# A change to a kernel

A Trainium2 kernel in raw Bass. Each change is traced through the code before it is run; then its result is given, and at the end why.

## The inputs

From the reference program:

~~~python
kernel_name = 'mk_gnn_resnorm_d4_gnn_r8_8b0f88'
~~~

The reference program's inputs, by name, type and shape:

~~~text
x: float32 [12500, 32]
src: int32 [212500]
dst: int32 [212500]
edge_attr_3: float32 [212500, 3]
L0_gnn_W1: float32 [32, 64]
L0_gnn_b1: float32 [64]
L0_gnn_W2: float32 [64, 64]
L0_gnn_b2: float32 [64]
L0_gnn_W3: float32 [64, 64]
L0_gnn_b3: float32 [64]
L0_gnn_W4: float32 [64, 32]
L0_gnn_b4: float32 [32]
L2_gnn_W1: float32 [64, 32, 32]
L2_gnn_R1: float32 [32, 32]
L2_gnn_b1: float32 [32]
L2_gnn_g1: float32 [32]
L2_gnn_be1: float32 [32]
L2_gnn_W2: float32 [64, 32, 32]
L2_gnn_R2: float32 [32, 32]
L2_gnn_b2: float32 [32]
L2_gnn_g2: float32 [32]
L2_gnn_be2: float32 [32]
L2_gnn_W3: float32 [64, 32, 32]
L2_gnn_R3: float32 [32, 32]
L2_gnn_b3: float32 [32]
L2_gnn_g3: float32 [32]
L2_gnn_be3: float32 [32]
L3_gnn_w: float32 [4, 32, 32]
L3_gnn_fc_w: float32 [1, 64]
L3_gnn_fc_b: float32 [1]
L3_gnn_bias: float32 [32]
~~~

## The kernel

This version passes the check below. Parts that the changes do not touch are left out, as marked.

~~~python
from contextlib import ExitStack
import concourse.bass as bass
from concourse import mybir
F32 = mybir.dt.float32
BF16 = mybir.dt.bfloat16
F16 = mybir.dt.float16
F8 = mybir.dt.float8e4
I32 = mybir.dt.int32
ALU = mybir.AluOpType
ACT = mybir.ActivationFunctionType
AX = mybir.AxisListType
DVE = mybir.EngineType.DVE
P = 128
N = 12500
C = 32
HID = 64
NT = -(-N // P)
NP = NT * P
# ... lines 19 to 21 left out
TW = 12
GW = 144
SUB = 4
SUBS = G // SUB
# ... lines 26 to 28 left out
RING = 4
TURNS = ET // (RING * G)
HALVES = RING * TURNS
WIN = P
BT = 7
BN = BT * P
QT = P // C
QUADS = (0, BT - QT)
BLOCKS = NT // BT
RCH = ET // P
LINEAR = ["gin1", "gin2", "gcn1", "gcn2"]
# ... lines 40 to 43 left out
PN = PAIR * KN
# ... lines 45 to 49 left out
NCH = 9
HIS = 11
# ... lines 52 to 55 left out
DENSE_NODES = {"gin1": 9800, "gin2": 8800, "gcn1": PAIRS * PN, "gcn2": PAIRS * PN}
UNIT = 2
UN = UNIT * PN
UNITS = {"gin1": DENSE_NODES["gin1"] // PN, "gin2": DENSE_NODES["gin2"] // UN, "gcn1": DENSE_NODES["gcn1"] // UN,
# ... lines 60 to 62 left out
PIECES = 6
# ... lines 64 to 69 left out
KS = 4
# ... lines 71 to 77 left out
SCAL = 2 * HEADS
# ... lines 79 to 97 left out
class Signal:
    WAY = ["close"]
    def __init__(self, sem, plan, lead=0, wide=None):
        self.sem, self.lead = sem, lead
        self.plans = {"close": plan, "wide": plan if wide is None else wide}
        self.bases = {}
        for way, events in self.plans.items():
            n, self.bases[way] = 0, {}
            for phase in events:
                self.bases[way][phase] = n
                n += events[phase]
    @property
    def plan(self):
        return self.plans[self.WAY[0]]
    def events(self, phase):
        return self.plan[phase]
    def done(self, phase, k):
        return k + (self.bases[self.WAY[0]][phase] + self.lead + 1)
def skipped(p, k, close):
    return ET - TILES if close and k == near_halves(p) - 1 else 0
def build(nc, x, src_tile, dst_tile, dst_base, half_base, src_row, dst_ext, attr_tile, gW1, gb1, gW2, gb2, gW3, gb3,
          gW4, gb4, sW, sR, sb_, sg, sbe, aw, fc_w, fc_b, abias, out):
    ctx = ExitStack()
    with ctx:
        def sb(name, shape, dt=F32):
            return ctx.enter_context(nc.sbuf_tensor(name, shape, dt))
        def sem(name):
            return ctx.enter_context(nc.semaphore(name))
        tab_h = nc.dram_tensor("tab_h", [NP, HID], F32).ap()
        tabs = {n: nc.dram_tensor(f"tab_{n}", [NP, C], F32).ap() for n in ("gcn1", "gcn2", "sp1", "sp2", "sp3")}
# ... lines 128 to 139 left out
        acc = big[:, 0:NP + WIN]
        rowch = big[:, :].rearrange("p (c e) -> p c e", c=SCAL)
        nodes = sb("nodes", [P, SCAL * ET])
# ... lines 143 to 146 left out
        tb = nodes[:, tb_at:tb_at + NT * C].rearrange("p (t c) -> p t c", c=C)
# ... lines 148 to 276 left out
        ident = sb("ident", [P, P])
        ident4 = sb("ident4", [P, C])
# ... lines 279 to 323 left out
        ps = ctx.enter_context(nc.psum_tensor("ps", [P, 8, 512], F32))
# ... lines 325 to 329 left out
        AGGREGATES = [p for p in PASSES if p != "collect"]
# ... lines 331 to 334 left out
        onehot_ready = Signal(sem("onehot_ready"), {**{p: near_halves(p) + 1 for p in LINEAR}, "apply": chunked},
                              wide={p: halves + (p in LINEAR) for p in AGGREGATES})
        sums_ready = Signal(sem("sums_ready"), {**near_subs, "apply": chunked * SUBS}, lead=RING * SUBS, wide=every)
        added = Signal(sem("added"), {p: SUB * near_subs[p] for p in LINEAR}, lead=2 * SUB,
                       wide={p: ET for p in AGGREGATES})
        u_ready = Signal(sem("u_ready"), {**made_u, "apply": chunked * SUBS}, lead=RING * SUBS, wide=made_u)
        ut_ps = Signal(sem("ut_ps"), {}, lead=2, wide={p: subs for p in SPLINE})
        ut_ready = Signal(sem("ut_ready"), {}, lead=2, wide={p: subs for p in SPLINE})
        z_ready = Signal(sem("z_ready"), {}, lead=4, wide={p: 2 * subs for p in SPLINE})
        y_ready = Signal(sem("y_ready"), {}, lead=4 * SUBS, wide={p: 2 * subs for p in SPLINE})
        msg_ready = Signal(sem("msg_ready"), {}, wide={p: 2 * subs for p in SPLINE})
        v_ready = Signal(sem("v_ready"), {p: ET for p in SPLINE}, lead=2 * G, wide={})
        mom_ps = Signal(sem("mom_ps"), {p: ET for p in SPLINE}, lead=8, wide={})
        mom_added = Signal(sem("mom_added"), {p: ET for p in SPLINE}, lead=8, wide={})
        mom_zero = Signal(sem("mom_zero"), {p: halves + 2 for p in SPLINE}, wide={})
        agg_ps = Signal(sem("agg_ps"), {p: halves + 1 for p in SPLINE}, lead=2, wide={})
        agg_added = Signal(sem("agg_added"), {**{p: halves + 1 for p in SPLINE}, "apply": chunked}, lead=2, wide={})
        lo_made = Signal(sem("lo_made"), {"gin1": KT // SUB}, wide={})
        code_made = Signal(sem("code_made"), {"gin1": KT}, wide={})
        built = Signal(sem("built"), {"gin1": KT}, lead=CODE_RING, wide={})
        evicted = Signal(sem("evicted"), {"gin1": KT // KSTEP}, lead=3, wide={})
        pair_used = Signal(sem("pair_used"), {"gin1": UNITS["gin1"]}, lead=2, wide={})
        piece_used = Signal(sem("piece_used"), {p: UNITS[p] * NCH for p in LINEAR[1:]}, lead=PIECES, wide={})
        unit_added = Signal(sem("unit_added"), UNITS, lead=4, wide={})
# ... lines 359 to 369 left out
        parts_ready = sem("parts_ready")
        acc_clear = sem("acc_clear")
        counts_out = [sem("counts_out0"), sem("counts_out1")]
        piece_in = [sem(f"piece_in{r}") for r in range(PIECES)]
        far_known = sem("far_known")
        close_made = sem("close_made")
        basis_made = Signal(sem("basis_made"), {p: halves for p in SPLINE}, wide={})
        hat_step = Signal(sem("hat_step"), {p: 3 * halves for p in SPLINE}, wide={})
# ... lines 378 to 384 left out
        scal_copied = Signal(sem("scal_copied"), {"collect": halves}, lead=RING)
# ... lines 386 to 392 left out
        bas_ready = Signal(sem("bas_ready"), {}, lead=2, wide={"gin1": halves})
# ... lines 394 to 414 left out
        NODE = ["gin1", "gin2", "gcn1", "gcn2", "sp1", "sp2", "sp3", "apply"]
        HIDDEN = ["gin1", "gin2"]
        hid_ps = Signal(sem("hid_ps"), {p: BLOCKS for p in HIDDEN})
        hid_ready = Signal(sem("hid_ready"), {p: BLOCKS for p in HIDDEN}, lead=2)
        fm_ps = Signal(sem("fm_ps"), {"gin1": BLOCKS})
        out_ps = Signal(sem("out_ps"), {p: BLOCKS for p in NODE}, lead=2)
        out_done = Signal(sem("out_done"), {p: BLOCKS for p in NODE}, lead=4)
# ... lines 422 to 430 stand in the diff
        from_pe = sem("from_pe")
        to_act = sem("to_act")
        from_act = sem("from_act")
        cstaged = Signal(sem("cstaged"), {}, wide={"rows": SCAL, "tiles": HEADS})
        cturn_ps = Signal(sem("cturn_ps"), {}, lead=2, wide={"rows": SCAL, "tiles": HEADS})
        cturned = Signal(sem("cturned"), {}, lead=1, wide={"rows": SCAL, "tiles": HEADS})
        LEADS = {"pe": [sums_ready, ut_ps, z_ready, mom_ps, agg_ps, out_ps, turned_ps, proj_ps, cturn_ps],
                 "dve": [added, u_ready, y_ready, v_ready, mom_added, agg_added, bas_ready, out_done, proj_done,
                         unit_added],
                 "act": [ut_ready, hid_ready, fm_done, turned, cturned, scal_copied, evicted]}
        LEADS["pe"] += [built, piece_used, pair_used]
        def lead_in(eng, name):
            for s in LEADS[name]:
                eng.sem_inc(s.sem, s.lead)
        def two_ways(eng, rest, counters=()):
            eng.wait_ge(far_known, 1)
            is_far = eng.value_load(far_i[0:1, 0:1], min_val=0, max_val=1)
            before = [c[0] for c in counters]
# ... lines 449 to 451 left out
            for c, n in zip(counters, before):
                c[0] = n
            with eng.Else():
                Signal.WAY[0] = "wide"
                rest(False)
            Signal.WAY[0] = "close"
        def ring_uses(p, close, r):
            n = 0
            for q in PASSES[1 if close else 0:PASSES.index(p)]:
# ... lines 461 to 463 left out
        def pieces_before(p, r):
            return sum(len(range(r, UNITS[q] * NCH, PIECES)) for q in LINEAR[1:LINEAR.index(p)])
# ... lines 466 to 472 left out
        def subs_after(p, c):
            total, chunks = near_halves(p) * SUBS, (UNITS[p] - 1) * NCH
            first, last = (max(n - NCH, 0) * total // chunks for n in (c, c + 1))
# ... lines 476 to 478 left out
        def late_here(turn, at_, each):
            return [(q, n) for q in LATE for t, s, u, n in late_places(q)
                    if t == turn and at_ == (10 * s + 7 + 2 * u if each == 1 else 20 * s + 23 + 4 * u)]
        def late_before(turn, f):
            return sum((t, 10 * s + 7) < (turn, f) for q in LATE for t, s, u, n in late_places(q))
# ... lines 484 to 486 left out
        def hold(eng, name, s, value):
            eng.wait_ge(s, value)
            if name == "pool":
                eng.sem_inc(asked_pool, 1)
# ... lines 491 to 532 left out
        def _(sp):
            sp.dma_start(xn[:, :, :], x.rearrange("(t p) c -> p t c", p=P)).then_inc(xload, 16)
            for dst, src in ((target.bitcast(I32), dst_tile), (first_target.bitcast(I32), dst_base.broadcast_to([P, ET])),
                             (base[:, :], dst_base)):
                sp.dma_start(dst, src).then_inc(xload, 16)
            def store_table(p):
                n = STORES.index(p)
                src = {"gin2": tb_h, "gcn1": tb, "gcn2": tb, "collect": tb_att}.get(p, xc[:, :, :])
                for q, (t0, t1) in enumerate(TABLE_PARTS):
                    sp.wait_ge(table_ready, PARTS * n + q + 1)
                    sp.dma_start(TABLE[p].rearrange("(t p) c -> p t c", p=P)[:, t0:t1, :],
                                 src[:, t0:t1, :]).then_inc(stored, 16)
# ... lines 545 to 569 left out
            def store_pairs():
                with sp.Fori(0, PAIRS // 2) as i:
                    for h in range(2):
                        j = 2 * i + h
                        sp.wait_ge(evicted.sem, evicted.done("gin1", STEPS * j + (STEPS - 1)))
                        sp.dma_start(counts_d[bass.ds(j, 1), :, :, :].rearrange("g c p n -> p (g c) n"),
                                     staged_out[:, h, :].rearrange("p (c n) -> p c n", c=NCH)).then_inc(counts_out[h], 16)
            def load_segments(q):
# ... lines 578 to 581 left out
                for dst, src in ((dst_row, dst_ext[1 + e0:1 + e0 + P * n]), (before_row, dst_ext[e0:e0 + P * n]),
                                 (after_row, dst_ext[2 + e0:2 + e0 + P * n]), (self_row, flat_src[e0:e0 + P * n])):
                    sp.dma_start(dst[:, 0:n].bitcast(I32), src.rearrange("(p e) -> p e", p=P)).then_inc(seg_in, 16)
            def load_rows(q, j):
                first, n, before = chunk_halves(q)
                k, m = first + j, before + j
# ... lines 588 to 602 left out
            def rest(close):
# ... lines 604 to 607 left out
                sp.wait_ge(counted, 1)
                sp.dma_start(cnt_d.unsqueeze(0), acc[C:C + 1, 0:NP]).then_inc(cnt_out, 16)
                sp.wait_ge(cnt_out, 16)
                sp.dma_start(cnt_rows[:, :], cnt_d.rearrange("(t p) -> t p", p=P)).then_inc(cnt_in, 16)
                for p in PASSES[1:-1]:
                    store_table(p)
                    if p == "sp1" and not close:
# ... lines 615 to 621 stand in the diff
                        collect_in_chunks()
                        continue
                    if p == "collect":
                        for dst, src in ((t1, dst_ext[1:1 + P * ET]), (pen_f, dst_ext[0:P * ET]),
                                         (pen_b, dst_ext[2:2 + P * ET])):
                            sp.dma_start(dst.bitcast(I32), src.rearrange("(p e) -> p e", p=P)).then_inc(seg_in, 16)
                        sp.dma_start(pen_self.bitcast(I32), src_row).then_inc(seg_in, 16)
                    if not close and p in SPLINE:
                        sp.wait_ge(proj_done.sem, proj_done.done(p, BLOCKS - 1))
                    if not close or p == "gin2":
                        index_loads(p, close)
                    if p == "gin2" and close:
                        sp.wait_ge(parts_ready, 2)
# ... lines 635 to 649 left out
        def _(pool):
            pool.memset(rw[:, :, :], 0.0).then_inc(rw_clear, 1)
            pool.memset(ones[:, :], 1.0).then_inc(consts, 1)
            pool.memset(ident[:, :], 0.0).then_inc(consts, 1)
# ... lines 654 to 656 left out
            pool.affine_select(out=ident[:, :], in_=ident[:, :], compare_op=ALU.not_equal, fill=1.0, base=0,
# ... lines 658 to 662 left out
            pool.memset(acc[:, :], 0.0).then_inc(consts, 1)
            single_src = src_row.rearrange("p e -> (p e)").rearrange("(e c) -> e c", c=1)
            single_dst = dst_ext.rearrange("(e c) -> e c", c=1)
            def rows_of_tiles(c0, c1):
                for c in range(c0, c1):
                    pool.indirect_dma_start(
                        out=dst_rows[:, c, :], out_offset=None, in_=single_dst,
                        in_offset=bass.IndirectOffsetOnAxis(ap=tile_edge[:, c:c + 1], axis=0),
                    ).then_inc(dst_rows_in, 16)
            def edges_of_chunk(q):
                to_src, to_dst = chunk_edges(q)
                for c in range(EARLY):
                    for to, single, at_ in ((to_src, single_src, first_edge), (to_dst, single_dst, first_ext)):
                        pool.indirect_dma_start(
                            out=to[:, c, :].bitcast(I32), out_offset=None, in_=single,
                            in_offset=bass.IndirectOffsetOnAxis(ap=at_[:, q * EARLY + c:q * EARLY + c + 1], axis=0),
# ... lines 679 to 685 left out
            def gathers(p, close=True):
                near, ring = close and p in UNITS, ring_of(p, close)
                turns, hpt = (near_halves(p) // RING if near else TURNS), RING
                if near and p != "gin1":
                    before = LINEAR[LINEAR.index(p) - 1]
                    for b in range(BLOCKS):
                        cols = slice(b * BN, (b + 1) * BN if b < BLOCKS - 1 else NP + WIN)
                        hold(pool, "pool", out_ps.sem, out_ps.done(before, b))
# ... lines 694 to 702 stand in the diff
                    hold(pool, "pool", ones_set, 1)
                def half(k, r, use, held):
                    if p in SPLINE:
                        hold(pool, "pool", u_ready.sem, u_ready.done(p, SUBS * (k - RING) + SUBS - 1))
                    elif p == "collect":
                        hold(pool, "pool", scal_copied.sem, scal_copied.done(p, k - RING))
# ... lines 709 to 714 left out
                    for t in range(G - last):
# ... lines 716 to 719 left out
                        pool.indirect_dma_start(
                            out=rows(p, r)[:, t, 0:ROW[p]], out_offset=None, in_=TABLE[p],
                            in_offset=bass.IndirectOffsetOnAxis(ap=place, axis=0),
# ... lines 723 to 733 left out
                if close and p == "gin2":
# ... lines 735 to 750 left out
        def _(pe):
# ... lines 752 to 826 left out
            def near_gin1(p):
# ... lines 828 to 845 left out
                def turn_late(q, n, k):
# ... lines 847 to 852 left out
                    nc.tensor.transpose(ps[:, 6, P:2 * P], part[:, n % EARLY, :], ident[:, :]).then_inc(late_turned_ps, 1)
                def turn_(turn, phase, k=None, y=0, i=0):
                    for x in range(2):
                        for e in range(STEPS):
# ... lines 857 to 863 left out
                            if turn == 0 and x == 1 and e == DENSE_FROM:
                                pe.wait_ge(parts_ready, 1)
# ... lines 866 to 871 left out
            def piece_product_by_columns(c, r, landed, bank):
# ... lines 873 to 875 left out
                for t in range(c * HIS, min((c + 1) * HIS, NT)):
                    got = piece(r)[:, :, (t - c * HIS) * PN:(t - c * HIS + 1) * PN]
# ... lines 878 to 884 left out
                last.then_inc(piece_used.sem, 1)
            def piece_product_by_quarters(c, r, landed, bank):
                hold(pe, "pe", piece_in[r], landed * 16)
                pe.sem_inc(asked_pe, 1)
                for t in range(c * HIS, min((c + 1) * HIS, NT)):
                    got = piece(r)[:, :, (t - c * HIS) * PN:(t - c * HIS + 1) * PN]
                    for q in range(3):
                        n = 3 * t + q
                        at_ = n % QT * C
                        to = ps[at_:at_ + C, bank, 0:UN].rearrange("p (g n) -> p g n", g=UNIT)
                        last = nc.tensor.matmul(to, parts3g[:, t, q * C:(q + 1) * C], got, start=(n < QT),
                                                stop=(n >= 3 * NT - QT))
                last.then_inc(piece_used.sem, 1)
            def near_pass(p):
                ring = ring_of(p, True)
                pe.wait_ge(parts_ready, LINEAR.index(p) + 1)
# ... lines 901 to 944 left out
            def half_sums(p, q):
                first, n, before = chunk_halves(q)
# ... lines 947 to 959 left out
            def turn_rows(q):
# ... lines 961 to 963 left out
                for c in range(SCAL):
                    before = SCAL * q + c - 3
# ... lines 966 to 983 left out
            def turn(name):
                proj = {"sp1": rw[:, 0, :], "sp2": rw[:, 1, :], "sp3": rw[:, 2, :], "collect": v8[:, :]}.get(name)
                with pe.Fori(0, BLOCKS // 2) as i:
                    for h in range(2):
                        b = 2 * i + h
                        hold(pe, "pe", tstaged.sem, tstaged.done(name, b))
                        pe.wait_ge(turned.sem, turned.done(name, b - 2))
                        if proj is None:
                            for j in range(BT):
                                last = nc.tensor.transpose(flat(2 * h, BN, C)[:, j * P:(j + 1) * P],
                                                           stn[:, h, j, :], ident[:, :])
                        else:
                            for q, j in enumerate(QUADS):
                                last = nc.tensor.transpose(ps[:, 2 * h, q * P:(q + 1) * P],
                                                           stn[:, h, j:j + QT, :].rearrange("p t c -> p (t c)"),
                                                           ident[:, :])
                        last.then_inc(turned_ps.sem, 1)
                    if proj is not None:
                        for h in range(2):
                            b, w = 2 * i + h, proj.shape[-1] // QT
                            hold(pe, "pe", turned.sem, turned.done(name, b))
                            pe.wait_ge(proj_done.sem, proj_done.done(name, b - 2))
                            for q, j in enumerate(QUADS):
                                last = nc.tensor.matmul(ps[:, 4 + h, j * w:(j + QT) * w],
                                                        xt[:, h, q * P:(q + 1) * P], proj, start=True, stop=True)
                            last.then_inc(proj_ps.sem, 1)
            def sums_complete(eng, name, p, close):
                if p in added.plan:
                    hold(eng, name, added.sem, added.done(p, added.events(p) - 1))
                if close and p in UNITS:
# ... lines 1014 to 1016 left out
            def node_phase(p, close):
                sums_complete(pe, "pe", p, close)
                tile = (lambda m, b, j: acc[0:m, (b * BT + j) * P:(b * BT + j + 1) * P])
                block_halves = ((0, 512), (512, BN))
                def hidden_product(b):
# ... lines 1022 to 1024 left out
                    for c0, c1 in block_halves:
                        last = nc.tensor.matmul(flat(bank, BN, HID)[:, c0:c1], weight[0:kk, :],
                                                acc[0:kk, b * BN + c0:b * BN + c1], start=True, stop=True)
# ... lines 1028 to 1030 left out
                for b in range(BLOCKS):
# ... lines 1032 to 1038 left out
                    if p in HIDDEN and b + 1 < BLOCKS:
                        hidden_product(b + 1)
                    hold(pe, "pe", out_done.sem, out_done.done(p, b - 4))
                    if p == "gin1":
                        hold(pe, "pe", fm_done.sem, fm_done.done(p, b))
                    if p == "gin2":
                        hold(pe, "pe", hid_ready.sem, hid_ready.done(p, b))
                    for j in range(BT):
                        to = (lambda w: ps[:, 4 + b % 4, j * w:(j + 1) * w])
                        if p == "gin1":
                            last = nc.tensor.transpose(to(HID), tile(HID, b, j), ident[0:HID, 0:HID])
                        elif p == "gin2":
                            last = nc.tensor.matmul(to(C), hid[0:HID, b % 2, j * P:(j + 1) * P], w4[:, :], start=True, stop=True)
# ... lines 1052 to 1060 stand in the diff
            def col_sums():
                answer(lambda: nc.tensor.matmul(ps[:, 7, 0:C], ones[:, :], colsum[:, :], start=True, stop=True))
            def chunk_turns(name, n):
                with pe.Fori(0, n // 2) as i:
                    for h in range(2):
                        c = 2 * i + h
                        hold(pe, "pe", cstaged.sem, cstaged.done(name, c))
                        pe.wait_ge(cturned.sem, cturned.done(name, c - 1))
                        for r in range(RCH):
                            last = nc.tensor.transpose(flat(0, ET)[:, r * P:(r + 1) * P],
                                                       cst[h][:, r * P:(r + 1) * P], ident[:, :])
# ... lines 1072 to 1074 left out
            for b in range(BLOCKS):
                pe.wait_ge(turned.sem, turned.done("x", b - 2))
                for j in range(BT):
                    last = nc.tensor.transpose(flat(2 * (b % 2), BN, C)[:, j * P:(j + 1) * P], xn[:, b * BT + j, :],
                                               ident[:, :])
                last.then_inc(turned_ps.sem, 1)
            pe.wait_ge(turned.sem, turned.done("x", BLOCKS - 1))
# ... lines 1082 to 1089 left out
            for part, bank in ((chunk_code, 4), (next(iter(chunk_edges(0))), 5)):
                for c in range(EARLY):
                    last = nc.tensor.transpose(ps[:, bank, c * P:(c + 1) * P], part[:, c, :], ident[:, :])
                last.then_inc(grid_turned_ps, 1)
            answer(lambda: nc.tensor.transpose(ps[0:1, 7, 0:P], far[:, :], ident[:, :]))
            def rest(close):
                (near_gin1 if close else edge_pass)("gin1")
                if close:
                    pe.wait_ge(evicted.sem, evicted.done("gin1", KT // KSTEP - 1))
                else:
                    pe.wait_ge(grid_turned, 2)
                pe.wait_ge(loads, 16 * len(LOADS))
                node_phase("gin1", close)
                answer(lambda: nc.tensor.transpose(ps[:, 7, 0:NT], cnt_rows[:, :], ident[0:NT, 0:NT]))
# ... lines 1104 to 1110 stand in the diff
                    (moments if close else edge_pass)(p)
                    node_phase(p, close)
                    col_sums()
                    col_sums()
                turn("collect")
                if close:
                    for q in range(len(STARTS)):
# ... lines 1118 to 1121 left out
                else:
                    chunk_turns("rows", SCAL)
                    carries()
                    chunk_turns("tiles", HEADS)
# ... lines 1126 to 1129 left out
        def _(act):
# ... lines 1131 to 1141 left out
            def turn(name):
                with act.Fori(0, BLOCKS // 2) as i:
                    for h in range(2):
                        b = 2 * i + h
                        hold(act, "act", turned_ps.sem, turned_ps.done(name, b))
                        if name in PROJ:
                            hold(act, "act", proj_ps.sem, proj_ps.done(name, b - 2))
                            dst, src = xt[:, h, 0:len(QUADS) * P], ps[:, 2 * h, 0:len(QUADS) * P]
                        else:
                            dst, src = acc[0:C, bass.ds(b * BN, BN)], flat(2 * h, BN, C)
                        nc.scalar.activation(dst, src, ACT.Copy).then_inc(turned.sem, 1)
            def hidden(p):
                bias = {"gin1": b1c, "gin2": b3c}[p]
# ... lines 1155 to 1161 left out
                for b in range(BLOCKS):
                    if p == "gin1":
# ... lines 1164 to 1166 left out
                        nc.scalar.activation(acc[0:HID, b * BN:(b + 1) * BN], flat(2, BN, HID), ACT.Relu,
                                             bias=b2c[:, :]).then_inc(fm_done.sem, 1)
                    if b + 1 < BLOCKS:
# ... lines 1170 to 1177 left out
            def evict_counts():
                def turn_(turn):
                    for x in range(2):
                        out_ = staged_counts[:, x, 0:NT * PN].rearrange("p (m q w) -> p m q w", q=PAIR, w=KN)
                        for e in range(STEPS):
                            f = STEPS * x + e
                            ring = (2 * STEPS * turn + f) % 3
                            if (turn, x, e) == (0, 1, 0):
                                act.wait_ge(parts_ready, 1)
                            if e == 0:
                                hold(act, "act", counts_out[x], 16 * turn + 16)
                                hold(act, "act", pair_used.sem, pair_used.done("gin1", 2 * turn + (x - 2)))
                            act.wait_ge(built.sem, built.done("gin1", TURN_K * turn + (KSTEP * f + KSTEP - 1)))
                            nc.scalar.activation(out_[:, :, KSTEP * e:KSTEP * (e + 1), :],
                                                 ps[:, 2 * ring:2 * ring + KSTEP, 0:KC].rearrange("p q (m w) -> p m q w", w=KN),
                                                 ACT.Copy, saturate=False).then_inc(evicted.sem, 1)
# ... lines 1194 to 1202 stand in the diff
                with act.Fori(0, HALVES // 2) as i:
                    for h in range(2):
                        for s in range(SUBS):
                            g = SUBS * (2 * i + h) + s
                            hold(act, "act", ut_ps.sem, ut_ps.done(p, g))
                            act.wait_ge(z_ready.sem, z_ready.done(p, 2 * (g - 2) + 1))
                            nc.scalar.activation(ut[:, s % 2, :, :].rearrange("p t n -> p (t n)"), ps[:, s % 2, :],
# ... lines 1210 to 1230 left out
            def collect_in_chunks():
                def keep(k):
                    r, got = k % RING, []
# ... lines 1234 to 1236 left out
                    for q in range(len(STARTS)):
                        first, n, _ = chunk_halves(q)
                        if first <= k < first + n:
                            to = tile_of[q % 2][:, :, (k - first) * G:(k - first + 1) * G]
                            last = nc.scalar.activation(to, rows("collect", r)[:, :, C:L3ROW].rearrange("p t c -> p c t"), ACT.Copy)
# ... lines 1242 to 1261 left out
            def chunk_turns(name, n):
                with act.Fori(0, n // 2) as i:
                    for h in range(2):
# ... lines 1265 to 1267 left out
                        if name == "rows":
                            dst = big[:, bass.ds(c * ET, ET)]
                        else:
                            src = src.rearrange("p (r q) -> p r q", r=RCH)
                            dst = nodes[:, bass.ds(c * ET, ET)].rearrange("p (q r) -> p r q", r=RCH)
                        nc.scalar.activation(dst, src, ACT.Copy).then_inc(cturned.sem, 1)
# ... lines 1274 to 1280 left out
            for b in range(BLOCKS):
                act.wait_ge(turned_ps.sem, turned_ps.done("x", b))
                nc.scalar.activation(acc[0:C, b * BN:(b + 1) * BN], flat(2 * (b % 2), BN, C), ACT.Copy).then_inc(turned.sem, 1)
            act.wait_ge(rw_clear, 1)
            for dst, src in LOADS:
                act.dma_start(dst, src).then_inc(loads, 16)
# ... lines 1287 to 1291 left out
            def rest(close):
# ... lines 1293 to 1296 left out
                act.wait_ge(loads, 16 * len(LOADS))
                hidden("gin1")
                if close:
                    for h in range(2):
                        act.wait_ge(counts_out[h], 16 * (1 + PAIRS // 2))
                    load_counts("gin2")
                hidden("gin2")
# ... lines 1304 to 1312 stand in the diff
                    hold(act, "act", proj_ps.sem, proj_ps.done(p, BLOCKS - 1))
                    (clear_moments if close else copy_turned_rows)(p)
                    root(N)
                root(C)
                turn("collect")
                if close:
                    collect_in_chunks()
                else:
# ... lines 1321 to 1324 left out
                    chunk_turns("tiles", HEADS)
# ... lines 1326 to 1328 left out
        def _(dve):
# ... lines 1330 to 1335 left out
            def link(ins):
                count[0] += 1
                ins.then_inc(chain, 1)
                dve.wait_ge(chain, count[0])
            class TurnLink:
                def __init__(self, i, n):
                    self.i, self.n, self.k = i, n, 0
                def __call__(self, ins):
                    self.k += 1
                    assert self.k <= self.n
                    ins.then_inc(turn_chain, 1)
# ... lines 1347 to 1350 left out
            def ask_act(ins):
                to_act_n[0] += 1
                ins.then_inc(to_act, 1)
                dve.wait_ge(from_act, to_act_n[0])
            def ask_pe(ins):
                to_pe_n[0] += 1
                ins.then_inc(to_pe, 1)
# ... lines 1358 to 1362 left out
            def layer_norm():
                link(v.tensor_reduce(stat[:, :], yn, axis=AX.X, op=ALU.add))
# ... lines 1365 to 1370 left out
            def batch_norm(l):
# ... lines 1372 to 1376 left out
                for c in range(C):
                    ins = v.bn_stats(stats6[:, c, :], yn[:, 0:full, c])
# ... lines 1379 to 1395 left out
                for t0, t1 in TABLE_PARTS:
                    n = t1 - t0
                    link(v.tensor_tensor(yn[:, t0:t1, :], yn[:, t0:t1, :], over_groups(rstd[:, :], n), ALU.mult))
                    ins = v.tensor_tensor(xc[:, t0:t1, :], yn[:, t0:t1, :], over_groups(mean[:, :], n), ALU.add)
                    if l < 2:
                        ins.then_inc(table_ready, 1)
                    else:
                        link(ins)
            def turn(name):
                src = {"x": xn[:, :, :], "gin2": tb, "gcn1": tb, "collect": xn[:, :, :]}.get(name, xc[:, :, :])
                with dve.Fori(0, BLOCKS // 2) as i:
                    for h in range(2):
                        b = 2 * i + h
                        hold(dve, "dve", turned_ps.sem, turned_ps.done(name, b - 2))
                        v.tensor_copy(stn[:, h, :, :], src[:, bass.ds(b * BT, BT), :]).then_inc(tstaged.sem, 1)
                    if name in PROJ:
                        for h in range(2):
                            b = 2 * i + h
                            dve.wait_ge(proj_ps.sem, proj_ps.done(name, b))
                            if name == "collect":
                                got = ps[:, 4 + h, 0:BT * SCAL].rearrange("p (t c) -> p t c", c=SCAL)
                                ins = v.tensor_scalar(tb_att[:, bass.ds(b * BT, BT), C:L3ROW], got, 1.0, None, ALU.mult)
                            else:
                                got = ps[:, 4 + h, 0:BT * C].rearrange("p (t c) -> p t c", c=C)
                                bias = sbr[:, SPLINE.index(name), :].unsqueeze(1).broadcast_to([P, BT, C])
                                ins = v.tensor_tensor(rn[:, bass.ds(b * BT, BT), :], got, bias, ALU.add)
                            ins.then_inc(proj_done.sem, 1)
                if name in PROJ:
                    dve.wait_ge(proj_done.sem, proj_done.done(name, BLOCKS - 1))
                else:
                    dve.wait_ge(turned.sem, turned.done(name, BLOCKS - 1))
            def node_phase(p, close):
                if p in added.plan:
                    dve.wait_ge(added.sem, added.done(p, added.events(p) - 1))
                if close and p in UNITS:
# ... lines 1431 to 1435 left out
                for b in range(BLOCKS):
                    tiles = slice(b * BT, (b + 1) * BT)
                    hold(dve, "dve", out_ps.sem, out_ps.done(p, b))
                    w = HID if p == "gin1" else C
                    got = ps[:, 4 + b % 4, 0:BT * w].rearrange("p (t c) -> p t c", c=w)
                    if p == "gin1":
                        v.tensor_copy(tb_h[:, tiles, :], got).then_inc(out_done.sem, 1)
                    elif p == "gin2":
                        v.tensor_tensor(yn[:, tiles, :], got, b4r[:, :].unsqueeze(1).broadcast_to([P, BT, C]),
                                        ALU.add).then_inc(out_done.sem, 1)
                    elif p == "apply":
                        v.scalar_tensor_tensor(yn[:, tiles, :], got, 1.0 / HEADS,
                                               abr[:, :].unsqueeze(1).broadcast_to([P, BT, C]), ALU.mult,
# ... lines 1449 to 1458 stand in the diff
                        scale, dst = {"gcn1": (dinv2, tb), "gcn2": (dinv, yn)}.get(p, (rcnt, yn))
                        v.tensor_tensor(dst[:, tiles, :], got, over_features(scale[:, tiles], BT),
                                        ALU.mult).then_inc(out_done.sem, 1)
                dve.wait_ge(out_done.sem, out_done.done(p, BLOCKS - 1))
            def make_basis(tl, i, h):
                hold(dve, "dve", attr_in[h], (i + 1) * 16)
                hold(dve, "dve", bas_out[h], i * 16)
# ... lines 1466 to 1483 left out
            def one_hots_ahead(p, k, h, s):
                hold(dve, "dve", sums_ready.sem, sums_ready.done(p, SUBS * (k - 2) + s))
                tiles = slice(s * SUB, (s + 1) * SUB)
                ins = v.tensor_tensor(oh_rows[:, h, tiles, :], iota_f[:, 0:WIN].unsqueeze(1).broadcast_to([P, SUB, WIN]),
                                      loc[:, bass.ds(k * G + s * SUB, SUB)].unsqueeze(2).broadcast_to([P, SUB, WIN]),
                                      ALU.is_equal)
                if s == SUBS - 1:
                    ins.then_inc(onehot_ready.sem, 1)
            def add_windows(p, k, s, firsts):
                m, g = acc_rows(p), SUBS * k + s
                hold(dve, "dve", sums_ready.sem, sums_ready.done(p, g))
                for q in range(SUB):
                    window = acc[0:m, bass.ds(firsts[s * SUB + q], WIN)]
# ... lines 1497 to 1499 left out
            def weight_rows(p, k, h, r, s, close=False, uses=None):
                g, t0 = SUBS * k + s, s * SUB
                if close:
                    quarter_landed(dve, "dve", p, r, s, uses)
                if p == "apply":
                    hold(dve, "dve", sums_ready.sem, sums_ready.done(p, g - 2))
                    wts = tilech[:, 0:HEADS, bass.ds(k * G + t0, SUB)].rearrange("p h t -> p t h")
                else:
# ... lines 1508 to 1511 left out
                    wts = near_basis[:, h, t0:t0 + SUB, :] if close else bs[:, h, t0:t0 + SUB, 0:KS]
# ... lines 1513 to 1515 left out
            def messages(p, k, h, s, half, tl):
                u, t0 = 2 * (SUBS * k + s) + half, s * SUB + 2 * half
# ... lines 1518 to 1523 left out
                v.tensor_reduce(msg[:, s % 2, 2 * half:2 * half + 2, :],
                                zb[:, half, :, :, :].rearrange("p t k c -> p t c k"),
                                axis=AX.X, op=ALU.add).then_inc(msg_ready.sem, 1)
# ... lines 1527 to 1588 left out
            def code_one_hots(n, b):
                if b % SUB == 0:
                    hold(dve, "dve", built.sem, built.done("gin1", n - SUB - 1))
                    for q in range(SUB):
                        ins = v.tensor_scalar(lo_oh[:, (b // SUB) % 2, q, :], code_iota[:, 0:P],
                                              src_lo[:, bass.ds(n + q, 1)], None, ALU.is_equal)
                    ins.then_inc(lo_made.sem, 1)
# ... lines 1596 to 1598 left out
            def near_gin1(p):
                def add_pair(j, h, n_added):
                    dve.wait_ge(added.sem, added.done(p, n_added - 1))
                    hold(dve, "dve", pair_used.sem, pair_used.done(p, j))
                    to = acc[0:SPLIT1, bass.ds(j * PN, PN)]
                    v.tensor_tensor(to, to, ps[0:SPLIT1, 7, 256 * h:256 * h + PN], ALU.add).then_inc(unit_added.sem, 1)
                def turn_(turn, k=None, y=0):
                    if k is not None:
                        firsts = firsts_from(k * G + DENSE[p], G)
                    for b in range(TURN_K):
# ... lines 1609 to 1622 left out
                        if 0 <= s < SUBS and q < SUB:
                            if s % 2 == 0 and q == 0:
                                dve.wait_ge(unit_added.sem, unit_added.done(p, 2 * turn + (x - 2)))
# ... lines 1626 to 1635 left out
                def split_step(n):
# ... lines 1637 to 1645 left out
                    else:
                        link(v.tensor_tensor(lo, x_left, mid, ALU.subtract))
                        dve.sem_inc(parts_ready, 1)
# ... lines 1649 to 1653 left out
            def near_pass(p):
                def add_unit(u, n_added):
                    dve.wait_ge(added.sem, added.done(p, n_added - 1))
                    hold(dve, "dve", piece_used.sem, piece_used.done(p, NCH * u + (NCH - 1)))
                    to = acc[:, u * UN:(u + 1) * UN]
                    v.tensor_tensor(to, to, ps[:, u % 4, 0:UN], ALU.add).then_inc(unit_added.sem, 1)
                    dve.wait_ge(unit_added.sem, unit_added.done(p, u))
                dve.wait_ge(acc_clear, BLOCKS * LINEAR.index(p))
# ... lines 1662 to 1676 left out
            def split_rows(p):
# ... lines 1678 to 1687 left out
                dve.sem_inc(parts_ready, 1)
            def moments(p):
# ... lines 1690 to 1693 left out
                def basis_step(k, h, step):
# ... lines 1695 to 1697 left out
                    if step == 0:
                        a = all_attr[:, bass.ds(k * (3 * G), 3 * G)]
                        ins = v.scalar_tensor_tensor(flat_hat, a.unsqueeze(2).broadcast_to([P, 3 * G, KS]), 0.0,
                                                     iota_f[:, 0:KS].unsqueeze(1).broadcast_to([P, 3 * G, KS]),
                                                     ALU.max, ALU.subtract)
                    elif step == 1:
                        ins = v.scalar_tensor_tensor(flat_hat, flat_hat, -1.0, flat_hat, ALU.mult, ALU.min)
                    elif step == 2:
                        ins = v.tensor_scalar(flat_hat, flat_hat, 1.0, 0.0, ALU.add, ALU.max)
# ... lines 1707 to 1713 left out
                    ins.then_inc(hat_step.sem, 1)
# ... lines 1715 to 1723 left out
                def add_moments(k, h, t, at_):
# ... lines 1725 to 1728 left out
                    to = mom[:, h, :, bass.ds(at_, TW)]
                    got = moment_place(t).rearrange("p (k j) -> p k j", j=TW)
                    v.tensor_tensor(to, to, got, ALU.add).then_inc(mom_added.sem, 1)
                def add_aggregate(k, h):
# ... lines 1733 to 1735 left out
                    to = acc[0:C, bass.ds(first, GW)]
                    v.tensor_tensor(to, to, ps[0:C, 4 + h, 0:GW], ALU.add).then_inc(agg_added.sem, 1)
# ... lines 1738 to 1786 left out
            def half_sums(p, q):
                first, n, before = chunk_halves(q)
                def add_half(j, h, to_node):
# ... lines 1790 to 1792 left out
                    to = acc[:, bass.ds(to_node, GW)]
                    v.tensor_tensor(to, to, ps[:, 4 + h, 0:GW], ALU.add).then_inc(agg_added.sem, 1)
# ... lines 1795 to 1832 left out
            def scan_rows(chans, op0, op1, penalty, neutral, backward, local=t1, n=ET):
# ... lines 1834 to 1843 left out
                edge, dst = (P, carry[:, 0:P]) if backward else (0, carry[:, 1:P + 1])
# ... lines 1845 to 1877 left out
            def attention_chunk(q):
                n = SIZES[q]
                dst, before, after, selfs, own, dstf = (a[:, 0:n] for a in (dst_row, before_row, after_row, self_row,
# ... lines 1881 to 2032 left out
            def rest(close):
# ... lines 2034 to 2041 left out
                if close:
                    link(v.tensor_copy(code_iota, code_i))
                    cut_off("gin1", ALU.subtract)
                    dve.wait_ge(turned.sem, turned.done("x", BLOCKS - 1))
# ... lines 2046 to 2052 left out
                else:
                    dve.wait_ge(turned.sem, turned.done("x", BLOCKS - 1))
# ... lines 2055 to 2064 left out
                link(v.tensor_reduce(v8r[:, :], vtmp[:, :, :], axis=AX.X, op=ALU.add))
                link(v.memset(v8[:, :], 0.0))
                for q in range(QT):
                    link(v.tensor_copy(v8[q * C:(q + 1) * C, q * SCAL:(q + 1) * SCAL], v8r[q * C:(q + 1) * C, :]))
                dve.wait_ge(fm_done.sem, fm_done.done("gin1", BLOCKS - 1))
# ... lines 2070 to 2075 left out
                aggregate("gin2")
                node_phase("gin2", close)
                link(v.tensor_tensor(yn, yn, xn[:, :, :], ALU.add))
                layer_norm()
                ask_act(v.tensor_copy(dinv2[:, :], dinv2[:, :]))
                link(v.reciprocal(dinv[:, :], stat[:, :]))
                link(v.tensor_tensor(dinv2[:, :], dinv[:, :], dinv[:, :], ALU.mult))
# ... lines 2083 to 2093 stand in the diff
                layer_norm()
                link(v.tensor_copy(xc[:, :, :], xn[:, :, :]))
                for l, p in enumerate(SPLINE):
                    if l == 0:
                        table()
                    else:
                        dve.wait_ge(table_ready, PARTS * (STORES.index(p) + 1))
                    link(v.memset(acc[0:C, :], 0.0))
                    turn(p)
# ... lines 2103 to 2112 left out
                turn("collect")
                table()
                if close:
                    link(v.memset(acc[:, :], 0.0))
# ... lines 2117 to 2120 left out
                else:
# ... lines 2122 to 2127 left out
                    chunk_turns("tiles", HEADS)
                    table()
                    link(v.memset(acc[:, :], 0.0))
# ... lines 2131 to 2136 left out
def kernel(x, src, dst, edge_attr_3, L0_gnn_W1, L0_gnn_b1, L0_gnn_W2, L0_gnn_b2, L0_gnn_W3, L0_gnn_b3, L0_gnn_W4,
# ... lines 2138 to 2143 left out
    x, src, dst, attr = (np.asarray(a) for a in (x, src, dst, edge_attr_3))
    x_pad = np.concatenate([x, np.zeros((NP - N, C), x.dtype)])
    pad = np.full(P * ET - E, N, src.dtype)
    src_pad, dst_pad = np.concatenate([src, pad]), np.concatenate([dst, pad])
# ... lines 2148 to 2175 left out
~~~

## The check

Each version is built for the chip and then run in the instruction-level simulator with its race detector on. The run must end, and the outputs must be finite and agree with the reference within bounds. A version can fail by a data race, a semaphore race, a deadlock, NaN or inf, wrong values, a read of memory that it has not written, or a refusal by the build. The simulator fills memory that was never written with NaN and refuses most reads of bytes that still belong to an earlier tile.

## Change 1, to the kernel above

~~~diff
--- before.py
+++ after.py
@@ -422,9 +422,10 @@
         fm_done = Signal(sem("fm_done"), {"gin1": BLOCKS}, lead=1)
         TURNED = ["x", "gin2", "gcn1", "sp1", "sp2", "sp3", "collect"]
         PROJ = ["sp1", "sp2", "sp3", "collect"]
-        tstaged = Signal(sem("tstaged"), {p: BLOCKS for p in TURNED[1:]})
-        turned_ps = Signal(sem("turned_ps"), {p: BLOCKS for p in TURNED}, lead=2)
-        turned = Signal(sem("turned"), {p: BLOCKS for p in TURNED}, lead=2)
+        close_turned = {p: BLOCKS for p in TURNED if p not in ("gin2", "gcn1")}
+        tstaged = Signal(sem("tstaged"), {p: BLOCKS for p in PROJ}, wide={p: BLOCKS for p in TURNED[1:]})
+        turned_ps = Signal(sem("turned_ps"), close_turned, lead=2, wide={p: BLOCKS for p in TURNED})
+        turned = Signal(sem("turned"), close_turned, lead=2, wide={p: BLOCKS for p in TURNED})
         proj_ps = Signal(sem("proj_ps"), {p: BLOCKS for p in PROJ}, lead=2)
         proj_done = Signal(sem("proj_done"), {p: BLOCKS for p in PROJ}, lead=2)
         to_pe = sem("to_pe")
@@ -615,7 +616,7 @@
                         for h in range(2):
                             sp.wait_ge(bas_out[h], 16 * (HALVES // 2))
                     if p == "gcn2" and close:
-                        sp.wait_ge(parts_ready, len(UNITS))
+                        sp.wait_ge(out_done.sem, out_done.done(p, BLOCKS - 1))
                         sp.wait_ge(stored, 16 * PARTS * (STORES.index(p) + 1))
                         sp.dma_start(all_attr, attr_tile).then_inc(all_attr_in, 16)
                     if p == "collect" and close:
@@ -694,9 +695,7 @@
                         if p == "gin2":
                             pool.memset(acc[HID:P, cols], 0.0).then_inc(acc_clear, 1)
                         else:
-                            pool.memset(acc[C:2 * C, cols], 0.0)
-                            pool.memset(acc[2 * C:3 * C, cols], 0.0)
-                            pool.memset(acc[3 * C:P, cols], 0.0).then_inc(acc_clear, 1)
+                            pool.memset(acc[:, cols], 0.0).then_inc(acc_clear, 1)
                 if p != "gin1":
                     hold(pool, "pool", stored, 16 * PARTS * (STORES.index(p) + 1))
                 else:
@@ -1052,9 +1051,7 @@
                         elif p == "apply":
                             last = nc.tensor.matmul(to(C), tile(P, b, j), wh[:, :], start=True, stop=True)
                         elif close and p in UNITS:
-                            w = P
-                            parts = ps[:, 2 * (b % 4) + j // SUB, (j % SUB) * w:(j % SUB + 1) * w]
-                            last = nc.tensor.transpose(parts, tile(w, b, j), ident[0:w, 0:w])
+                            last = nc.tensor.matmul(to(C), tile(P, b, j), ident4[:, :], start=True, stop=True)
                         else:
                             last = nc.tensor.transpose(to(C), tile(C, b, j), ident[0:C, 0:C])
                     last.then_inc(out_ps.sem, 1)
@@ -1104,7 +1101,7 @@
                 for p in LINEAR[1:]:
                     (near_pass if close else edge_pass)(p)
                     node_phase(p, close)
-                    if p != "gcn2":
+                    if p != "gcn2" and not close:
                         turn(p)
                 for p in SPLINE:
                     turn(p)
@@ -1194,9 +1191,11 @@
                 for turn in range(PAIRS // 2):
                     turn_(turn)
             def load_counts(p):
+                before = 0 if p == "gin2" else UNITS[LINEAR[LINEAR.index(p) - 1]] * NCH
                 for c in range(UNITS[p] * NCH):
                     (u, ch), r = divmod(c, NCH), c % PIECES
-                    hold(act, "act", piece_used.sem, piece_used.done(p, c - PIECES))
+                    last_here = c - PIECES if c >= PIECES or not before else -1 - (before - 1 - r) % PIECES
+                    hold(act, "act", piece_used.sem, piece_used.done(p, last_here))
                     act.dma_start(landing(r), counts_d[UNIT * u:UNIT * (u + 1), ch, :, :]
                                   .rearrange("g p n -> p g n")).then_inc(piece_in[r], 16)
             def copy_turned_rows(p):
@@ -1304,9 +1303,10 @@
                 root(C)
                 answer(lambda: nc.scalar.activation(stat[:, :], dinv2[:, :], ACT.Sqrt))
                 for p in ("gcn1", "gcn2"):
-                    turn(LINEAR[LINEAR.index(p) - 1])
                     if close:
                         load_counts(p)
+                    else:
+                        turn(LINEAR[LINEAR.index(p) - 1])
                 root(C)
                 for p in SPLINE:
                     turn(p)
@@ -1449,10 +1449,7 @@
                                                ALU.add).then_inc(out_done.sem, 1)
                     elif close and p in UNITS:
                         scale, dst = {"gcn1": (dinv2, tb), "gcn2": (dinv, yn)}[p]
-                        for t0, n in ((0, SUB), (SUB, BT - SUB)):
-                            parts = ps[:, 2 * (b % 4) + t0 // SUB, 0:n * P].rearrange("p (t q c) -> p t c q", q=QT, c=C)
-                            ins = v.tensor_reduce(dst[:, b * BT + t0:b * BT + t0 + n, :], parts, axis=AX.X, op=ALU.add)
-                        ins.then_inc(out_done.sem, 1)
+                        v.tensor_tensor(dst[:, tiles, :], got, tb[:, tiles, :], ALU.add).then_inc(out_done.sem, 1)
                         dve.wait_ge(out_done.sem, out_done.done(p, b))
                         link(v.tensor_tensor(dst[:, tiles, :], dst[:, tiles, :], over_features(scale[:, tiles], BT), ALU.mult))
                     else:
@@ -2083,11 +2080,13 @@
                 link(v.tensor_scalar(tb, xn[:, :, :], 0.0, None, ALU.max))
                 link(v.tensor_tensor(tb, tb, over_features(dinv[:, :]), ALU.mult))
                 table()
-                turn("gin2")
+                if not close:
+                    turn("gin2")
                 aggregate("gcn1")
                 node_phase("gcn1", close)
                 table()
-                turn("gcn1")
+                if not close:
+                    turn("gcn1")
                 aggregate("gcn2")
                 node_phase("gcn2", close)
                 link(v.tensor_tensor(yn, yn, xn[:, :, :], ALU.add))
~~~

### Trace

1. The hunks, in order.
 - Signals: `tstaged`, `turned_ps` and `turned` lose "gin2" and "gcn1" in the close plan; the wide plan is kept.
 - SP: the `all_attr` load waits on `out_done` of gcn2 instead of `parts_ready`.
 - Pool: three memsets of `acc[C:P]` become one of `acc[:, cols]`.
 - PE node phase: 128-wide transposes over eight banks become `ident4` products into `to(C)`, banks 4 to 7.
 - PE, ACT and DVE: `turn("gin2")` and `turn("gcn1")` run only when not close.
 - ACT `load_counts`: a new index for the first six slots of a pass.
 - DVE node phase: two reductions become one add of `got` and `tb`.

2. Signal plans. BLOCKS is 98/7 = 14. Close `turned` had bases x 0, gin2 14, gcn1 28, sp1 42; now it has x 0, sp1 14. `done(phase, k)` is k + base + lead + 1. For sp1, b = 0, PE waits `turned.done("sp1", -2)` = -2+14+2+1 = 15. The lead 2 and the 14 "x" increments give 16, so it passes. At b = 13 DVE waits `turned_ps.done("sp1", 11)` = 28, reached after sp1 block 11. For `tstaged` sp1 has base 0 and b = 0 needs 1. "x" runs before the two ways split, and its base is 0 in both plans. Are the two turns removed on every engine that counts? PE has `p != "gcn2" and not close`; ACT has the `else: turn(...)`; DVE has two `if not close`. All three agree. No printed close line asks for `turned.done("gin2")` or `done("gcn1")`.

3. Does anything in `acc[0:C]` still need the removed ACT write? Formerly the turn wrote the transposed table there as the own-node term. Now Pool clears `acc[:, cols]` with one `acc_clear` increment per block, so gin2 ends at 14, gcn1 at 28 and gcn2 at 42. DVE waits `acc_clear >= BLOCKS * LINEAR.index(p)`: 14, 28, 42. The last slice runs to `NP + WIN`, so the tail is cleared too. The own-node term returns as `tb` in the node phase.

4. May the larger memset race with earlier users of rows 0 to 31? Pool holds `out_ps.done(before, b)`. For gcn1, `before` is gin2: PE's output product b waits for `hid_ready` b, which follows the hidden product that read `acc[0:kk]` of block b. Block b+1's hidden product reads other columns. For gcn2, `before` is gcn1: the matmuls reading `tile(P, b, j)` end with `last.then_inc(out_ps.sem, 1)`, and the Trainium skill's TensorE page says matmuls complete in program order. DVE's earlier additions to `acc` precede PE's reads by `sums_complete`. The race closes with the semaphore chain, for block 0, a middle one and block 13.

5. The `ident4` product. `tile(P, b, j)` is [128, 128] and `ident4` is [128, 32], so the output is [128 nodes, 32]. `piece_product_by_quarters` places partial sums at partition `n % QT * C`; the old reduction summed q in `(t q c)`. An `ident4` of four stacked 32 by 32 identities gives that same sum. Its fill is in left-out lines; its name and shape fit that use. Seven outputs take 7*32 = 224 fp32 of one bank. Each is `start=True, stop=True` on disjoint columns; clearing written bits does not clear data, so the earlier outputs stay.

6. PSUM banks. Block b uses bank 4 + b%4 and PE holds `out_done.done(p, b - 4)`. Block 4 therefore returns to bank 4 only after DVE has finished block 0. Block 0 of gcn1 needs gin2's block 10, finished earlier. Could the next near pass write a bank still being read, now that the turn between is gone? PE's `near_pass` begins with `pe.wait_ge(parts_ready, LINEAR.index(p) + 1)`. DVE increments that in `split_rows`, after the node phase whose end is `dve.wait_ge(out_done.sem, out_done.done(p, BLOCKS - 1))`. The PSUM collision has no opening here.

7. The DVE add. `got` is [128, 7, 32] in PSUM and `tb[:, tiles, :]` matches it in SBUF: one PSUM input, which is legal. For gcn1, `dst` is `tb` with the identical pattern, so it is an exact in-place add. The following scale by `dinv2` gives dinv2*(sum + tb). For gcn2 it gives dinv*(sum + tb) in `yn`. Both equal what the old path made with the table inside `acc`. `dve.wait_ge(out_done...)` stands between the add and the scale.

8. Is `tb` intact at that point? For gcn1 it is linked as relu times dinv; for gcn2 node phase gcn1 wrote it. `split_rows` lies in left-out lines, and whether it leaves `tb` unaltered cannot be read. The visible gin1 analogue has a separate `x_left`. The one visible possible overwriter is the `all_attr` load, and its wait moved to the last gcn2 `out_done`, raised by the add that reads `tb`. The table store reads `tb` before gcn1 overwrites it, because gathers hold on `stored`.

9. Can the moved SP wait deadlock? SP has run `store_table("gcn2")` before it, so the gathers' table is on its way. In the printed rest of that iteration `index_loads` needs not close or gin2, and the parts wait is for gin2. The sp1 store follows gcn2 in any case. DVE alone raises `out_done` in the printed lines, so the wait has one meaning.

10. `load_counts`. `piece_used` has lead 6. With gin2, `before` is 0, so c = 0 waits for 1, which the lead covers. For gcn1 let `before` be 9U. The last use of slot r is at before-1-((before-1-r)%6), relative -1 - (before-1-r)%6, as coded. If U is odd, before%6 = 3: r = 0 gives -1-2 = -3, index before-3, which is 0 mod 6. At r = 5, (before-6)%6 = 3, giving -4, index before-4, which is 5 mod 6. Without the turn, this is the hold that keeps a landing from covering an unused piece. It also leaves at most one DMA per `piece_in[r]` ahead of PE's consumption; the Trainium skill's DMA page warns that with two DMAs in flight on one semaphore the later one can fill the earlier one's count. c = 6 returns to slot 0 of the same pass.

11. Does ACT loading earlier wait in a circle? For gcn2 it needs the last gcn1 pieces, which PE consumes without further ACT work in the printed lines. In `rest`, gin2's load already precedes `hidden("gin2")`.

12. No printed line gives a fault. The riskiest new access is the late read of `tb`, closed against the attribute DMA by `sp.wait_ge(out_done.sem, out_done.done(p, BLOCKS - 1))`; the left-out split lines keep some doubt. The forecast is that the version passes.

Verdict before the run: it passes the check (chance of passing: 76 in 100).

### Result

The version passed the check. It also gave the right result on a Trainium2 chip.

## Why change 1 passed

A near version failed with a data race:

~~~text
RaceCondition: Single-core race (core 0)
WRITE(nodes) without proper synchronization with prior op WRITE(nodes) that updates piece_in0 to 1136, but this WRITE only waited on piece_in0 >= 1120. Both are SDMA packets (numbered per (queue, engine) ring, over the whole run, in the order their producers registered them): prior is packets on HWDGE queue of Activation (qActDynamicHW) engines 0,1,2,3,4,5,6,7,8,9,10,11,12,13,14,15 (#478 on engine 0); current is packets on HWDGE queue of Activation (qActDynamicHW) engines 0,1,2,3,4,5,6,7,8,9,10,11,12,13,14,15 (#481 on engine 0): same ring (engine 0), but no packet from #478 up to (not includin [cut]
[cut]
~~~

From that version to this one:

~~~diff
--- before.py
+++ after.py
@@ -1192,7 +1192,9 @@
                     turn_(turn)
             def load_counts(p):
+                before = 0 if p == "gin2" else UNITS[LINEAR[LINEAR.index(p) - 1]] * NCH
                 for c in range(UNITS[p] * NCH):
                     (u, ch), r = divmod(c, NCH), c % PIECES
-                    hold(act, "act", piece_used.sem, piece_used.done(p, c - PIECES))
+                    last_here = c - PIECES if c >= PIECES or not before else -1 - (before - 1 - r) % PIECES
+                    hold(act, "act", piece_used.sem, piece_used.done(p, last_here))
                     act.dma_start(landing(r), counts_d[UNIT * u:UNIT * (u + 1), ch, :, :]
                                   .rearrange("g p n -> p g n")).then_inc(piece_in[r], 16)
~~~

The easiest place to break was the start of a pass in `load_counts`, because `r` restarts at 0 while `piece_used` counts on. The old hold, `piece_used.done(p, c - PIECES)`, points to the piece six back. That piece used the same slot only if the previous pass had a multiple of six pieces.

With 9 pieces per unit, an odd unit count leaves remainder 3. Slot 0 was then last used three pieces back, and the old hold for c = 0 proves only the piece six back.

The near version's message fits this. Its packets #478 and #481 are three apart on the ring, and `piece_in0` was known to be 1120 (70 landings) while the prior write brings it to 1136 (71). Which pass boundary it was cannot be read here, since the factors of `PN`, `PAIR` and `KN`, are not printed.

Here `-1 - (before - 1 - r) % PIECES` gives -3 for r = 0, so ACT waits until PE has used that landing. The earlier kernel had the old hold too; ACT's `turn(LINEAR[LINEAR.index(p) - 1])`, which waits for PE's `turned_ps` after the previous pass, protected it. The deciding rule comes from the code and the message.

The trace in hindsight. The forecast was right, and step 10 decided it: for a remainder of 3 it recounts r = 0 to -3 and r = 5 to -4, and names the removed turn as what makes the hold necessary. Step 5 rested on the left-out fill of `ident4`, and step 8 on the left-out `split_rows`; the pass settles both for this run, in value, and the separate chip result agrees. Step 10 left the parity of the unit count open; the near version's message shows that a misaligned boundary does occur. The circular wait of step 11 did not occur.

To carry over. When a change removes work that separated two passes sharing a ring of DMA slots, recompute for the first trip of each slot which earlier use its wait names, especially where the slot index restarts and the previous count may not be a multiple of the ring size.
